# A change to a kernel

A Trainium2 kernel in raw Bass. Each change is traced through the code before it is run; then its result is given, and at the end why.

## The inputs

From the reference program:

~~~python
kernel_name = 'mk_macaron_d1_jaxref_r8_813a41'
~~~

The reference program's inputs, by name, type and shape:

~~~text
L0_attn_x: float32 [16, 512, 128]
L0_attn_Wq: float32 [128, 128]
L0_attn_bq: float32 [128]
L0_attn_Wk: float32 [128, 128]
L0_attn_bk: float32 [128]
L0_attn_Wv: float32 [128, 128]
L0_attn_bv: float32 [128]
L0_attn_Wo: float32 [128, 128]
L0_attn_bo: float32 [128]
L0_attn_head_mask: float32 [16]
L0_ffn_gate_w: float32 [8, 128]
L0_ffn_w_gate: float32 [8, 128, 176]
L0_ffn_w_up: float32 [8, 128, 176]
L0_ffn_w_down: float32 [8, 176, 128]
L0_ffn_sw_gate: float32 [128, 352]
L0_ffn_sw_up: float32 [128, 352]
L0_ffn_sw_down: float32 [352, 128]
~~~

## The kernel

This version passes the check below. Parts that the changes do not touch are left out, as marked.

~~~python
import concourse.bass as bass
from concourse import mybir
from contextlib import ExitStack
F32 = mybir.dt.float32
F32R = mybir.dt.float32r
BF16 = mybir.dt.bfloat16
ALU = mybir.AluOpType
ACT = mybir.ActivationFunctionType
AX = mybir.AxisListType
P = 128
D = 128
E, F, FS = 8, 176, 352
ROUTED, HID = E * F, E * F + FS
TILES = -(-HID // P)
RTILES = ROUTED // P
S = 512
NT = S // P
# ... lines 18 to 24 left out
PRODUCTS = ((0, 0), (0, 1), (1, 0))
# ... lines 26 to 30 left out
X_USES = ("m1", "o3", "norm", "out", "m2", "o0", "v", "x", "m3", "o1", "q", "k", "m0", "o2")
EPS = 1e-5
TOPK_EPS = 1e-20
SCALE = 2.5
# ... lines 35 to 45 left out
    def half(self, per, more=0):
        const = (self.k // 2) * per + more
        return const if isinstance(self.j, int) else self.j * per + const
    def step(self, n):
        return Turn(self.j, self.k + n)
    def of(self, dram):
        return dram[self.k] if isinstance(self.j, int) else dram[self.j * 2 + self.k]
def need(eng, sem, value):
    if isinstance(value, int) and value <= 0:
        return
    eng.wait_ge(sem, value)
# ... lines 57 to 67 left out
def setup(nc, dram, w, feed):
    with ExitStack() as ctx:
# ... lines 70 to 72 left out
        down = sb("down_full", [P, TILES, D])
        wq, wk = sb("wq_full", [P, D]), sb("wk_full", [P, D])
        wo, mask_rows = sb("wo_full", [P, D]), sb("mask_rows", [P, 1])
        selector = sb("selector_full", [PARTS * E, P])
# ... lines 77 to 82 left out
        bank = ctx.enter_context(nc.psum_tensor("p_setup", [P, S], F32))
        begin, second = Turn(0, 0), Turn(0, 1)
# ... lines 85 to 95 left out
        def _(sp):
            feed.load_in(sp, begin)
            feed.load_in(sp, second)
            sp.dma_start(w.gate_w[:], dram["gate_w_t"]).then_inc(gate_w_loaded, 16)
            sp.dma_start(w.rank[:], dram["rank"]).then_inc(rank_loaded, 16)
# ... lines 101 to 111 left out
            for dst, name in ((w.bv, "bv"), (w.bo, "bo")):
                sp.dma_start(dst[:], dram[name].rearrange("(a n) -> a n", a=1)
                             .to_broadcast([P, dram[name].shape[0]])).then_inc(attn_loaded, 16)
            sp.wait_ge(attn_loaded, 16 * 7)
        @block.tensor
        def _(pe):
            pe.wait_ge(ident_loaded, 16)
            feed.prep_transpose(pe, bank, begin)
            feed.prep_transpose(pe, bank, second)
            pe.wait_ge(gate_w_loaded, 16)
            feed.prep_logits(pe, bank, begin)
        @block.scalar
        def _(act):
# ... lines 125 to 135 left out
            feed.norm_apply(act, second)
            for n, (loaded, value, full, high, _) in enumerate(splits):
                act.wait_ge(loaded, value)
                nc.scalar.activation(high, full, ACT.Copy).then_inc(high_done, 1)
                if n == 0:
                    feed.xt_copy(act, bank, begin)
                    feed.xt_copy(act, bank, second)
# ... lines 143 to 157 left out
        def _(dve):
# ... lines 159 to 161 left out
            feed.norm_stats(dve, second)
            for part in range(3):
                feed.norm_var(dve, begin, part)
            for n, (_, _, full, high, low) in enumerate(splits):
                dve.wait_ge(high_done, n + 1)
                nc.vector.tensor_tensor(low, full, high.bitcast(F32), ALU.subtract).then_inc(low_done, 1)
                if n == 0:
# ... lines 169 to 172 left out
                    nc.vector.tensor_copy(w.selector[0:PARTS * E, :], selector[:])
                if n == 1:
                    dve.wait_ge(rank_loaded, 16)
                    for part in range(feed.EARLY_PARTS):
                        feed.route(dve, bank, begin, part)
            dve.wait_ge(attn_loaded, 16 * 7)
            nc.vector.tensor_scalar(w.wo[:], wo[:], mask_rows[:], None, ALU.mult)
            dve.wait_ge(low_done, len(splits))
class NormBuffers:
    def __init__(self, sb):
        self.stats = sb("stats", [P, NT, 6])
        self.mean_sum, self.mean_diff, self.m2 = sb("mean_sum", [P, NT]), sb("mean_diff", [P, NT]), sb("m2", [P, NT])
        self.mean, self.diff2, self.var_within = sb("mean", [P, NT]), sb("diff2", [P, NT]), sb("var_within", [P, NT])
        self.var_eps, self.rstd = sb("var_eps", [P, NT]), sb("rstd", [P, NT])
def normalisation(nc, dve, x_in, xn, n, x_in_loaded, stats_done, var_ready, rstd_ready, normed, xn_turned):
    V = nc.vector
    STEPS = 3
    def norm_stats(b):
# ... lines 191 to 193 left out
        last.then_inc(stats_done, 1)
    def norm_var(b):
        even_mean, even_m2, odd_mean, odd_m2 = (n.stats[:, :, i] for i in (1, 2, 4, 5))
        dve.wait_ge(stats_done, b.count(STEPS, 1))
        V.tensor_tensor(n.mean_sum[:], even_mean, odd_mean, ALU.add)
        V.tensor_tensor(n.mean_diff[:], even_mean, odd_mean, ALU.subtract)
        V.tensor_tensor(n.m2[:], even_m2, odd_m2, ALU.add).then_inc(stats_done, 1)
        dve.wait_ge(stats_done, b.count(STEPS, 2))
        V.tensor_scalar(n.mean[:], n.mean_sum[:], 0.5, None, ALU.mult)
        V.scalar_tensor_tensor(n.diff2[:], n.mean_diff[:], 0.25, n.mean_diff[:], ALU.mult, ALU.mult)
        V.tensor_scalar(n.var_within[:], n.m2[:], 1.0 / D, EPS, ALU.mult, ALU.add).then_inc(stats_done, 1)
        dve.wait_ge(stats_done, b.count(STEPS, 3))
        need(dve, rstd_ready, b.count(1))
        V.tensor_tensor(n.var_eps[:], n.diff2[:], n.var_within[:], ALU.add).then_inc(var_ready, 1)
    def norm_apply(b):
        dve.wait_ge(rstd_ready, b.count(1, 1))
        need(dve, xn_turned, b.count(1))
        for t in range(NT):
            last = V.tensor_scalar(xn[:, t, :], x_in[b.par][:, t, :], n.mean[:, t:t + 1],
                                   n.rstd[:, t:t + 1], ALU.subtract, ALU.mult)
        last.then_inc(normed, 1)
    return norm_stats, norm_var, norm_apply
def statistics(nc, dve, x_in, n, x_in_loaded, stats_done, var_ready, applied, steps_applied):
    V = nc.vector
    STEPS = 3
    def norm_stats(b):
# ... lines 220 to 222 left out
        last.then_inc(stats_done, 1)
    def norm_var(b):
        even_mean, even_m2, odd_mean, odd_m2 = (n.stats[:, :, i] for i in (1, 2, 4, 5))
        dve.wait_ge(stats_done, b.count(STEPS, 1))
        V.tensor_tensor(n.mean_sum[:], even_mean, odd_mean, ALU.add)
        V.tensor_tensor(n.mean_diff[:], even_mean, odd_mean, ALU.subtract)
        V.tensor_tensor(n.m2[:], even_m2, odd_m2, ALU.add).then_inc(stats_done, 1)
        dve.wait_ge(stats_done, b.count(STEPS, 2))
        need(dve, applied, b.count(steps_applied))
        V.tensor_scalar(n.mean[:], n.mean_sum[:], 0.5, None, ALU.mult)
        V.scalar_tensor_tensor(n.diff2[:], n.mean_diff[:], 0.25, n.mean_diff[:], ALU.mult, ALU.mult)
        V.tensor_scalar(n.var_within[:], n.m2[:], 1.0 / D, EPS, ALU.mult, ALU.add).then_inc(stats_done, 1)
        dve.wait_ge(stats_done, b.count(STEPS, 3))
        V.tensor_tensor(n.var_eps[:], n.diff2[:], n.var_within[:], ALU.add).then_inc(var_ready, 1)
    return norm_stats, norm_var
class AttentionFront:
    NORM_STEPS = 3
    PACK_DMA = (2 * len(PRODUCTS) + MAX_PARTS) * 16
    def __init__(self, nc, ctx, w, src):
# ... lines 242 to 245 left out
        self.x_in = pair(sb, "x_in", [P, NT, D])
        self.centred, self.xn = sb("centred", [P, NT, D]), sb("xn", [P, NT, D])
# ... lines 248 to 253 left out
        self.stats_done, self.var_ready, self.norm_step = sem("stats_done"), sem("var_ready"), sem("norm_step")
# ... lines 255 to 262 left out
    def pack_block(self, sp, b, o, c):
        part = PRODUCTS[c][o == "k"]
        sp.wait_ge((self.high_ready, self.low_ready)[part][o], b.count(1, 1))
        sp.dma_start(self.w.pack[o][b.par][c:P:STEP, :, :].bitcast(F32), (self.high, self.low)[part][o][:].bitcast(F32))\
            .then_inc(self.packed[b.par], 16)
    def clear_max_rows(self, sp, b):
        for m in range(MAX_PARTS):
            sp.dma_start(self.w.pack["q"][b.par][max_row(m):P:ROWS, :, :].bitcast(F32),
                         self.w.zero_rows[:].unsqueeze(1).to_broadcast([QUAD, NQ, S])).then_inc(self.packed[b.par], 16)
    def turn_x(self, pe, bank, b, n):
        need(pe, self.x_bank_drained, n)
        pe.wait_ge(self.norm_step, b.count(self.NORM_STEPS, self.NORM_STEPS))
        for t in range(NT):
            last = self.nc.tensor.transpose(bank[:, t * P:(t + 1) * P], self.xn[:, t, :], self.w.ident[:])
        last.then_inc(self.x_bank_filled, 1)
    def project_qk(self, pe, bank, b, weights, n):
# ... lines 279 to 281 left out
        matmul(bank[:], weights[0][:], self.xt_high[:], start=True, stop=False)
        matmul(bank[:], weights[1][:], self.xt_high[:], start=False, stop=False)
        matmul(bank[:], weights[0][:], self.xt_low[:], start=False, stop=True).then_inc(self.x_bank_filled, 1)
    def project_v(self, pe, bank, n):
        pe.wait_ge(self.x_bank_drained, n)
        for t in range(NT):
            last = self.nc.tensor.matmul(bank[:, t * P:(t + 1) * P], self.xt[:, t * P:(t + 1) * P], self.w.wv[:],
                                         start=True, stop=True)
        last.then_inc(self.x_bank_filled, 1)
    def x_copy(self, act, bank, b, n):
        act.wait_ge(self.x_bank_filled, n + 1)
        need(act, self.xt_low_ready, b.count(1))
        self.nc.scalar.activation(self.xt[:], bank[:], ACT.Copy).then_inc(self.x_bank_drained, 1)
# ... lines 295 to 297 left out
    def operand(self, act, bank, b, o, bias, n):
        act.wait_ge(self.x_bank_filled, n + 1)
        need(act, self.low_ready[o], b.count(1))
        self.nc.scalar.activation(self.full[o][:], bank[:], ACT.Identity, bias=bias[:])\
# ... lines 302 to 307 left out
    def centre(self, pool, b):
        per_row = self.norm.mean[:].unsqueeze(2).to_broadcast([P, NT, D])
        pool.wait_ge(self.var_ready, b.count(1, 1))
        self.nc.gpsimd.tensor_tensor(self.centred[:], self.x_in[b.par][:], per_row, ALU.subtract)\
            .then_inc(self.norm_step, 1)
    def root(self, pool, b):
        pool.wait_ge(self.var_ready, b.count(1, 1))
        self.nc.gpsimd.tensor_tensor(self.norm.rstd[:], self.norm.var_eps[:], self.w.minus_half[:, 0:NT], ALU.pow)\
            .then_inc(self.norm_step, 1)
    def scale(self, pool, b, turned):
        per_row = self.norm.rstd[:].unsqueeze(2).to_broadcast([P, NT, D])
        pool.wait_ge(self.norm_step, b.count(self.NORM_STEPS, 2))
        need(pool, self.x_bank_filled, turned)
        self.nc.gpsimd.tensor_tensor(self.xn[:], self.centred[:], per_row, ALU.mult).then_inc(self.norm_step, 1)
    def x_rest(self, pool, b):
        pool.wait_ge(self.xt_high_ready, b.count(1, 1))
        self.nc.gpsimd.tensor_tensor(self.xt_low[:], self.xt[:], self.xt_high[:].bitcast(F32),
                                     ALU.subtract).then_inc(self.xt_low_ready, 1)
    def operand_low(self, pool, b, o):
        pool.wait_ge(self.high_ready[o], b.count(1, 1))
        self.nc.gpsimd.tensor_tensor(self.low[o][:], self.full[o][:], self.high[o][:].bitcast(F32), ALU.subtract)\
            .then_inc(self.low_ready[o], 1)
    def values(self, dve, bank, b, n):
        w = self.w
        dve.wait_ge(self.x_bank_filled, n + 1)
        self.nc.vector.tensor_tensor(w.values[b.par][:, :, :, 0:HD],
                                     bank[:].rearrange("p (t h d) -> p t h d", t=NT, d=HD),
                                     w.bv[:].rearrange("p (h d) -> p h d", d=HD).unsqueeze(1)
                                     .to_broadcast([P, NT, HEADS, HD]), ALU.add).then_inc(self.x_bank_drained, 1)
class FeedBuffers:
    def __init__(self, nc, ctx):
# ... lines 339 to 341 left out
        self.x_in = pair(sb, "x_in", [P, NT, D])
        self.xn = pair(sb, "xn", [P, NT, D])
# ... lines 344 to 346 left out
        self.moment = {n: sb(n, [P, NT2]) for n in
                       ("mean_sum", "mean_diff", "m2", "mean", "diff2", "var_within", "var_eps", "rstd", "shift")}
        self.small = {n: sb(n, [P, NT2, E]) for n in
                      ("z", "tanh", "first_ranks", "first", "z2", "is_second", "second_ranks", "second",
                       "chosen", "denominator", "exps", "inverse", "scores", "picked", "combine", "rest")}
        self.one = {n: sb(n, [P, NT2]) for n in
                    ("top", "first_rank", "top2", "second_rank", "total", "total_inv", "sum2", "sum2_eps", "sum2_inv")}
        self.combine_parts = sb("combine_parts", [P, NT2, PARTS * E], BF16)
class Feed:
    ROUTE_PARTS = (2, 3, 3, 3, 4, 3, 4, 4)
    ROUTE_STEPS = sum(ROUTE_PARTS)
    EARLY_PARTS = 4
    STATS_STEPS = 4
    def __init__(self, nc, ctx, name, w, buffers, src):
        self.nc, self.w = nc, w
        sem = lambda n: ctx.enter_context(nc.semaphore(f"{name}_{n}"))
        pair = lambda make, n, *a: [make(f"{n}{i}", *a) for i in range(2)]
        self.x_in, self.xn, self.xt = buffers.x_in, buffers.xn, buffers.xt
        self.xt_high, self.xt_low, self.stats = buffers.xt_high, buffers.xt_low, buffers.stats
        self.moment, self.small, self.one = buffers.moment, buffers.small, buffers.one
        self.combine_parts = buffers.combine_parts
        self.x_in_loaded = pair(sem, "x_in_loaded")
        self.stats_done, self.var_ready, self.rstd_ready = sem("stats_done"), sem("var_ready"), sem("rstd_ready")
        self.shift_ready = sem("shift_ready")
        self.normed, self.xn_turned, self.xt_copied = sem("normed"), sem("xn_turned"), sem("xt_copied")
        self.xt_high_ready, self.xt_low_ready = sem("xt_high_ready"), sem("xt_low_ready")
        self.logits_ready, self.z_ready, self.tanh_ready = sem("logits_ready"), sem("z_ready"), sem("tanh_ready")
# ... lines 374 to 379 stand in the diff
    def prep_transpose(self, pe, bank, b):
        pe.wait_ge(self.normed, b.count(1, 1))
        if b.par == 0:
            need(pe, self.combine_copied, b.half(1))
        else:
            pe.wait_ge(self.xt_copied, b.count(1))
        for t in range(NT):
            last = self.nc.tensor.transpose(bank[:, t * P:(t + 1) * P], self.xn[b.par][:, t, :], self.w.ident[:])
        last.then_inc(self.xn_turned, 1)
    def prep_logits(self, pe, bank, b):
        pe.wait_ge(self.xt_copied, b.count(1, 2))
        for t in range(2 * NT):
            half, cols = t // NT, slice(t % NT * P, (t % NT + 1) * P)
            last = self.nc.tensor.matmul(bank[:, t * E:(t + 1) * E], self.xt[half][:, cols],
                                    self.w.gate_w[:], start=True, stop=True)
        last.then_inc(self.logits_ready, 1)
    def norm_apply(self, act, b):
        act.wait_ge(self.shift_ready, b.half(1, 1))
        need(act, self.xn_turned, b.count(1, -1))
        for t in range(NT):
            at = b.par * NT + t
            last = self.nc.scalar.activation(self.xn[b.par][:, t, :], self.x_in[b.par][:, t, :], ACT.Identity,
                                        bias=self.moment["shift"][:, at:at + 1], scale=self.moment["rstd"][:, at:at + 1])
        last.then_inc(self.normed, 1)
    def xt_copy(self, act, bank, b):
        act.wait_ge(self.xn_turned, b.count(1, 1))
        need(act, self.logits_ready, b.half(1))
        need(act, self.xt_low_ready, b.count(1, -1))
        self.nc.scalar.activation(self.xt[b.par][:], bank[:], ACT.Copy).then_inc(self.xt_copied, 1)
# ... lines 409 to 417 stand in the diff
        self.nc.gpsimd.tensor_tensor(self.moment["rstd"][:], self.moment["var_eps"][:], self.w.minus_half[:],
                                ALU.pow).then_inc(self.rstd_ready, 1)
    def xt_rest(self, pool, b):
        pool.wait_ge(self.xt_high_ready, b.count(1, 1))
        self.nc.gpsimd.tensor_tensor(self.xt_low[b.par][:], self.xt[b.par][:], self.xt_high[b.par][:].bitcast(F32),
                                ALU.subtract).then_inc(self.xt_low_ready, 1)
    def norm_stats(self, dve, b):
        V = self.nc.vector
        dve.wait_ge(self.x_in_loaded[b.par], b.half(16, 16))
# ... lines 427 to 460 stand in the diff
            done[0] += 1
            dve.wait_ge(self.route_step, b.half(self.ROUTE_STEPS, done[0]))
# ... lines 463 to 509 stand in the diff
    NT2 = 2 * NT
    with ExitStack() as ctx:
        sb = lambda n, shape, dt=F32: ctx.enter_context(nc.sbuf_tensor(f"{name}_{n}", shape, dt))
        pb = lambda n, shape=(P, S): ctx.enter_context(nc.psum_tensor(f"{name}_{n}", list(shape), F32))
        sem = lambda n: ctx.enter_context(nc.semaphore(f"{name}_{n}"))
        pair = lambda make, n, *a: [make(f"{n}{i}", *a) for i in range(2)]
        x_res = pair(sb, "x_res", [P, NT, D])
        x_out = pair(sb, "x_out", [P, NT, D])
        combine_t = sb("combine_t", [P, 2, S], BF16)
        silu = pair(sb, "silu", [P, S])
        gated = pair(sb, "gated", [P, S])
        hidden = [sb(f"hidden{i}", [P, S]) for i in range(RING)]
        hid_high = [sb(f"hid_high{i}", [P, S], F32R) for i in range(RING)]
        hid_low = [sb(f"hid_low{i}", [P, S], F32R) for i in range(RING)]
        yt = sb("yt", [P, S])
        p_gate, p_up = pair(pb, "p_gate"), pair(pb, "p_up")
        p_spread = pb("p_spread")
        p_y = pair(pb, "p_y")
        p_prep = pb("p_prep")
        x_res_loaded, stored = pair(sem, "x_res_loaded"), pair(sem, "stored")
        zeroed = sem("zeroed")
        gate_ready, up_ready, spread_ready = sem("gate_ready"), sem("up_ready"), sem("spread_ready")
        silu_ready, gated_ready, weighted_ready = sem("silu_ready"), sem("gated_ready"), sem("weighted_ready")
        high_ready, low_ready, down_done = sem("high_ready"), sem("low_ready"), sem("down_done")
        y_copied, y_turned, out_ready = sem("y_copied"), sem("y_turned"), sem("out_ready")
        xt_high, xt_low = feed.xt_high, feed.xt_low
        xt_low_ready, combine_turned, combine_copied = feed.xt_low_ready, feed.combine_turned, feed.combine_copied
# ... lines 537 to 546 left out
        def _(sp):
            def batch(b, first, last):
# ... lines 549 to 562 left out
                if not first:
# ... lines 564 to 572 left out
        def _(pe):
# ... lines 574 to 577 left out
            def prep_combine(b):
                pe.wait_ge(feed.route_step, b.half(feed.ROUTE_STEPS, feed.ROUTE_STEPS))
                out = p_prep[:].bitcast(BF16)
                for t in range(NT2):
                    last = nc.tensor.transpose(out[0:PARTS * E, t * P:(t + 1) * P],
# ... lines 583 to 592 left out
            def spread(b):
                need(pe, weighted_ready, b.count(RTILES))
                pe.wait_ge(combine_copied, b.half(1, 1))
# ... lines 596 to 609 left out
            def batch(b, first, last):
                pe.wait_ge(xt_low_ready, b.count(1, 1))
                for f in range(TILES):
# ... lines 613 to 615 left out
                    elif not first:
                        down(b.step(-1), TILES + f - LAG)
                    if f == (1 if first else 0):
                        if first:
                            prep_combine(b)
                        spread(b)
                    if f == 4 and not first:
                        final_transpose(b.step(-1))
                    if followed(b) and b.par == 0:
                        if f == 8:
                            feed.prep_transpose(pe, p_prep, b.step(2))
                        if f == 11:
                            feed.prep_transpose(pe, p_prep, b.step(3))
                    if followed(b) and b.par == 1:
                        if f == 0:
                            feed.prep_logits(pe, p_prep, b.step(1))
# ... lines 632 to 634 left out
            def front_piece(at):
                c, d = following
                if at == 10:
                    pe.wait_ge(combine_copied, NB // 2)
                    front.turn_x(pe, p_prep, c, 0)
                if at == 15:
                    front.project_qk(pe, p_prep, c, w.wq, 1)
                if at == 17:
                    front.project_qk(pe, p_prep, c, w.wk, 2)
                if at == 18:
                    front.project_v(pe, p_prep, 3)
                if at == 20:
                    front.turn_x(pe, p_prep, d, 4)
                if at == 25:
                    front.project_qk(pe, p_prep, d, w.wq, 5)
                if at == 26:
                    front.project_qk(pe, p_prep, d, w.wk, 6)
# ... lines 652 to 658 left out
        def _(act):
            def combine_copy(b):
                act.wait_ge(combine_turned, b.half(1, 1))
                need(act, spread_ready, b.count(1))
                nc.scalar.activation(combine_t[0:PARTS * E, :, :].rearrange("p b s -> p (b s)"),
                                     p_prep[:].bitcast(BF16)[0:PARTS * E, :], ACT.Copy).then_inc(combine_copied, 1)
# ... lines 665 to 676 left out
                nc.scalar.activation(hid_high[s][0:n, :], hidden[s][0:n, :], ACT.Copy).then_inc(high_ready, 1)
            def y_copy(b):
                act.wait_ge(down_done, b.count(TILES, TILES))
                need(act, y_turned, b.count(1))
                nc.scalar.activation(yt[:], p_y[b.par][:], ACT.Copy).then_inc(y_copied, 1)
            def batch(b, first, last):
                for f in range(TILES):
                    silu_tile(b, f)
                    if first and f == 1:
                        combine_copy(b)
                    if f > 0:
                        high_tile(b, f - 1)
                    elif not first:
                        high_tile(b.step(-1), TILES - 1)
                    if f == 3 and not first:
                        y_copy(b.step(-1))
                    if f == 5 and not last:
                        need(act, up_ready, b.step(1).count(TILES, -TILES))
                        feed.xt_split(act, b.step(1))
                    if followed(b) and b.par == 0:
                        if f == 6:
                            feed.norm_apply(act, b.step(2))
                        if f == 8:
                            feed.norm_apply(act, b.step(3))
                        if f == 9:
                            feed.xt_copy(act, p_prep, b.step(2))
                        if f == 12:
# ... lines 704 to 710 stand in the diff
            def front_piece(at):
                c, d = following
                if at == 11:
                    front.x_copy(act, p_prep, c, 0)
                if at == 12:
                    front.x_split(act, 0)
                if at == 16:
                    front.operand(act, p_prep, c, "q", w.bq, 1)
                if at == 17:
                    front.operand_high(act, c, "q", 1)
                if at == 18:
                    front.operand(act, p_prep, c, "k", w.bk, 2)
                if at == 19:
                    front.operand_high(act, c, "k", 2)
                if at == 21:
                    front.x_copy(act, p_prep, d, 4)
                if at == 22:
                    front.x_split(act, 4)
                if at == 25:
                    front.operand(act, p_prep, d, "q", w.bq, 5)
                if at == 26:
                    front.operand_high(act, d, "q", 5)
                if at == 27:
                    front.operand(act, p_prep, d, "k", w.bk, 6)
            feed.tanh(act, Turn(0, 0))
            all_batches(act, batch)
            high_tile(Turn(0, NB - 1), TILES - 1)
# ... lines 738 to 741 left out
        def _(pool):
            def low_tile(b, f):
                n, s = width(f), slot(b, f)
                pool.wait_ge(high_ready, b.count(TILES, f + 1))
                nc.gpsimd.tensor_tensor(hid_low[s][0:n, :], hidden[s][0:n, :],
                                        hid_high[s][0:n, :].bitcast(F32), ALU.subtract).then_inc(low_ready, 1)
            def batch(b, first, last):
                for f in range(TILES):
                    if f > 0:
                        low_tile(b, f - 1)
                    elif not first:
# ... lines 753 to 758 left out
            def front_piece(at):
# ... lines 760 to 764 left out
                if at == 8:
                    front.scale(pool, c, 0)
# ... lines 767 to 772 left out
                if at == 16:
                    front.scale(pool, d, 1)
# ... lines 775 to 788 left out
        def _(dve):
            V = nc.vector
            def gated_tile(b, f):
                n, s = width(f), slot(b, f)
                dve.wait_ge(silu_ready, b.count(TILES, f + 1))
                dve.wait_ge(up_ready, b.count(TILES, f + 1))
                if f < RTILES:
                    out = gated[f % 2]
                else:
                    need(dve, low_ready, b.count(TILES, f + 1 - RING))
                    out = hidden[s]
                V.tensor_tensor(out[0:n, :], silu[f % 2][0:n, :], p_up[f % 2][0:n, :], ALU.mult).then_inc(gated_ready, 1)
            def weighted_tile(b, f):
                dve.wait_ge(gated_ready, b.count(TILES, f + 1))
                dve.wait_ge(spread_ready, b.count(1, 1))
                need(dve, low_ready, b.count(TILES, f + 1 - RING))
                V.tensor_tensor(hidden[slot(b, f)][:], gated[f % 2][:], p_spread[:], ALU.mult).then_inc(weighted_ready, 1)
            def residual(b):
                dve.wait_ge(y_turned, b.count(1, 1))
                dve.wait_ge(x_res_loaded[b.par], b.half(16, 16))
                need(dve, stored[b.par], b.half(16))
                V.scalar_tensor_tensor(x_out[b.par][:], p_y[b.par][:].rearrange("p (t d) -> p t d", d=D), 0.5,
                                       x_res[b.par][:], ALU.mult, ALU.add).then_inc(out_ready, 1)
            def batch(b, first, last):
                for f in range(TILES):
                    if 0 < f <= RTILES:
                        weighted_tile(b, f - 1)
                    gated_tile(b, f)
                    if f == 5 and not first:
                        residual(b.step(-1))
                    if followed(b) and b.par == 0:
# ... lines 820 to 831 stand in the diff
                if at == 2:
                    front_stats(c)
                if at == 3:
                    front_var(c)
                if at == 11:
                    front_stats(d)
                if at == 13:
                    front_var(d)
                if at == 19:
                    front.values(dve, p_prep, c, 3)
            if front:
                front_stats, front_var = statistics(nc, dve, front.x_in, front.norm, front.x_in_loaded,
                                                    front.stats_done, front.var_ready, front.norm_step,
                                                    front.NORM_STEPS)
            for part in range(feed.EARLY_PARTS, len(feed.ROUTE_PARTS)):
                feed.route(dve, p_prep, Turn(0, 0), part)
            all_batches(dve, batch)
            residual(Turn(0, NB - 1))
def attention(nc, w, front, feed, src, dst):
    UNITS = NQ * NT
    AHEAD = 8
    PAIRS = 2 * UNITS
    RING = 4 * QUAD
    MAX_DMA = MAX_PARTS * 16
    MAX_SPLIT = MAX_PARTS
    inv_sqrt = 1.0 / HD ** 0.5
    with ExitStack() as ctx:
        sb = lambda n, shape, dt=F32: ctx.enter_context(nc.sbuf_tensor(f"attn_{n}", shape, dt))
        pb = lambda n, shape=(P, S): ctx.enter_context(nc.psum_tensor(f"attn_{n}", list(shape), F32))
        sem = lambda n: ctx.enter_context(nc.semaphore(f"attn_{n}"))
        pair = lambda make, n, *a: [make(f"{n}{i}", *a) for i in range(2)]
        x_res = pair(sb, "x_res", [P, NT, D])
        x_bias = sb("x_bias", [P, NT, D])
        x_out = pair(sb, "x_out", [P, NT, D])
# ... lines 866 to 869 left out
        exps = [sb(f"exps{i}", [P, 2, S]) for i in range(RING // 2)]
        o_raw = pair(sb, "o_raw", [P, S])
        sums_inv = sb("sums_inv", [P, NT, QUAD])
        o_norm = sb("o_norm", [P, NT, D])
# ... lines 874 to 891 left out
        def uses(b, name):
            at = X_USES.index(name)
            missing = [(k, X_USES.index(u)) for k, names in absent.items() for u in names]
# ... lines 895 to 942 left out
        def _(pe):
# ... lines 944 to 966 left out
            def times_values(b, u):
# ... lines 968 to 971 left out
                if u == 0:
                    first_batch = isinstance(b.j, int) and b.k == 0
                    pe.wait_ge(x_bank_drained, FIRST_USES.index("v") + 1 if first_batch
                               else uses(b.step(-1), "v") + 1)
                for h in range(QUAD):
                    last = nc.tensor.matmul(p_o[h * COLS:(h + 1) * COLS, :],
                                            values[b.par][:, t, g * QUAD + h, :],
                                            exps[(2 * u + h // 2) % len(exps)][:, h % 2, :], start=t == 0, stop=t == NT - 1,
# ... lines 980 to 1024 left out
            def pieces(b, u, is_first, is_last):
# ... lines 1026 to 1035 left out
                if u == 5:
                    turn_max(b, 2, uses(b, "m2"))
# ... lines 1038 to 1055 left out
                if u == 14:
                    if is_last:
                        pe.wait_ge(feed.z_ready, 1)
# ... lines 1059 to 1081 left out
        def _(act):
# ... lines 1083 to 1087 left out
            def exponential(b, n):
                act.wait_ge(exp_tile, b.count(PAIRS, n + 1))
                need(act, pv_done, b.count(UNITS, (n - len(exps)) // 2 + 1))
                nc.scalar.activation(exps[n % len(exps)][:], score_bank("exp", b, n)[:], ACT.Exp, scale=inv_sqrt)\
# ... lines 1092 to 1117 left out
            def pieces(b, u, half, is_first):
# ... lines 1119 to 1128 left out
                if now == (5, 1):
                    copy_max(b, 2, uses(b, "m2"))
# ... lines 1131 to 1156 left out
        def _(pool):
            G = nc.gpsimd
            def split_max(b, g, turned):
# ... lines 1160 to 1162 left out
                G.tensor_tensor(out[:, 0, :, :], neg_max[g % 2][:], w.zeros[:], ALU.add).then_inc(max_split, 1)
                pool.wait_ge(max_split, b.count(MAX_SPLIT * NQ, MAX_SPLIT * g + 1))
                G.tensor_tensor(out[:, 1, :, :], neg_max[g % 2][:], out[:, 0, :, :].bitcast(F32), ALU.subtract)\
# ... lines 1166 to 1172 left out
            def add_bias(b, drained):
                pool.wait_ge(x_res_loaded[b.par], b.half(16, 16))
                need(pool, x_bank_drained, drained)
                G.tensor_tensor(x_bias[:], x_res[b.par][:], w.bo[:].unsqueeze(1).to_broadcast([P, NT, D]),
                                ALU.add).then_inc(bias_ready, 1)
            def batch(b, is_first, is_last):
# ... lines 1179 to 1183 left out
                if there(e):
                    front.centre(pool, e)
                    front.root(pool, e)
                    front.scale(pool, e, 5 if is_first else uses(a, "x") + 1)
                split_max(b, 2, uses(a, "m0") + 1 if not is_first else FIRST_USES.index("m0") + 1)
                add_bias(b, 0 if is_first else uses(b, "out") + 1)
                pack_max(b, 2, uses(b, "m2") + 1)
# ... lines 1191 to 1196 left out
                if there(c):
                    split_max(c, 0, uses(b, "m2") + 1)
# ... lines 1199 to 1206 left out
            pack_max(begin, 0, FIRST_USES.index("m0") + 1)
            every_batch(pool, batch)
        @block.vector
        def _(dve):
            V = nc.vector
            norm_stats, norm_var = statistics(nc, dve, front.x_in, front.norm, front.x_in_loaded,
                                              front.stats_done, front.var_ready, front.norm_step,
                                              front.NORM_STEPS)
            def take_max(b, u, half):
# ... lines 1216 to 1221 left out
                V.tensor_reduce(neg_max[g % 2][:, j:j + 2, t], score_bank("max", b, n)[:], AX.X, ALU.max,
# ... lines 1223 to 1226 left out
            def normalise(b, g, n):
                quads = p_x[:].rearrange("p (t h c) -> p t h c", t=NT, c=COLS)
                dve.wait_ge(x_bank_filled, n + 1)
                V.reciprocal(sums_inv[:], quads[:, :, :, HD]).then_inc(sums_inverted, 1)
                dve.wait_ge(sums_inverted, b.count(NQ, g + 1))
                out = o_norm[:, :, g * QUAD * HD:(g + 1) * QUAD * HD].rearrange("p t (h d) -> p t h d", d=HD)
                V.tensor_tensor(out, quads[:, :, :, 0:HD], sums_inv[:].unsqueeze(3)
                                .to_broadcast([P, NT, QUAD, HD]), ALU.mult).then_inc(x_bank_drained, 1)
            def residual(b, n):
# ... lines 1236 to 1238 left out
                V.tensor_tensor(x_out[b.par][:], p_x[:].rearrange("p (t d) -> p t d", d=D), x_bias[:],
                                ALU.add).then_inc(x_bank_drained, 1)
# ... lines 1241 to 1250 left out
            def feed_pieces(now):
# ... lines 1252 to 1256 left out
                if now in steps:
                    feed.norm_var(dve, following[0], steps[now])
                if now[0] in (12, 13):
                    feed.route(dve, p_x, following[0], 2 * (now[0] - 12) + now[1])
            def pieces(b, now, is_first):
                a, c, e = b.step(-1), b.step(1), b.step(2)
                if there(e):
                    if now == (2, 0):
                        norm_stats(e)
                    if now == (3, 0):
                        norm_var(e)
# ... lines 1268 to 1287 left out
class Weights:
    def __init__(self, nc, ctx):
# ... lines 1290 to 1292 left out
        self.down = both("down", [P, TILES, D])
        self.wq, self.wk = both("wq", [P, D]), both("wk", [P, D])
        self.wv, self.wo = sb("wv", [P, D]), sb("wo", [P, D])
        self.bq, self.bk, self.bv, self.bo = sb("bq", [P, 1]), sb("bk", [P, 1]), sb("bv", [P, D]), sb("bo", [P, D])
        self.gate_w = sb("gate_w", [P, E])
        self.rank = sb("rank", [P, NT, E])
# ... lines 1299 to 1305 left out
def program(nc, dram, out):
    after_ffn = nc.dram_tensor("after_ffn", [NB * S, D], F32, kind="Internal").ap()
    after_attn = nc.dram_tensor("after_attn", [NB * S, D], F32, kind="Internal").ap()
# ... lines 1309 to 1314 left out
        feed = Feed(nc, ctx, "ffn1", w, buffers, x)
# ... lines 1316 to 1320 left out
def kernel(**inputs):
# ... lines 1322 to 1333 left out
    arrays["rank"] = np.ascontiguousarray(np.broadcast_to(np.arange(E, 0, -1, dtype=np.float32), (P, NT, E)))
    tile_units = P // E
    units = lambda a: a.reshape(E, -1, RTILES, tile_units, a.shape[-1])
    by_tile = lambda a: units(a.transpose(0, 2, 1)[:, None]).transpose(4, 2, 0, 3, 1).reshape(D, ROUTED)
    arrays |= {"w_gate": by_tile(data["w_gate"]), "w_up": by_tile(data["w_up"]),
               "w_down": data["w_down"].reshape(E, RTILES, tile_units, D).transpose(0, 2, 1, 3).reshape(P, RTILES, D)}
    expert = np.arange(P) // tile_units
    arrays["selector"] = (np.arange(PARTS * E)[:, None] % E == expert[None, :]).astype(np.float32)
# ... lines 1342 to 1345 left out
    out = nc.dram_tensor("out", (NB, S, D), F32, kind="ExternalOutput").ap()
# ... lines 1347 to 1349 left out
~~~

## The check

Each version is built for the chip and then run in the instruction-level simulator with its race detector on. The run must end, and the outputs must be finite and agree with the reference within bounds. A version can fail by a data race, a semaphore race, a deadlock, NaN or inf, wrong values, a read of memory that it has not written, or a refusal by the build. The simulator fills memory that was never written with NaN and refuses most reads of bytes that still belong to an earlier tile.

## Change 1, to the kernel above

~~~diff
--- before.py
+++ after.py
@@ -374,6 +374,19 @@
         self.route_step = sem("route_step")
         self.combine_turned, self.combine_copied = sem("combine_turned"), sem("combine_copied")
         self.src_b = src.rearrange("(b p t) d -> b p t d", p=P, t=NT)
+    WIDE_IN_BANK = {"z": 1, "z2": 2, "is_second": 3, "second": 4, "chosen": 5, "tanh": 6, "combine": 2, "rest": 1}
+    NARROW_IN_BANK = ("first_rank", "second_rank", "total_inv", "sum2", "sum2_inv",
+                      "mean_sum", "m2", "mean", "var_within")
+    def wide(self, name, bank):
+        if bank is None or name not in self.WIDE_IN_BANK:
+            return self.small[name][:]
+        at = self.WIDE_IN_BANK[name] * 2 * NT * E
+        return bank[:, at:at + 2 * NT * E].rearrange("p (t e) -> p t e", e=E)
+    def narrow(self, name, bank):
+        if bank is None or name not in self.NARROW_IN_BANK:
+            return (self.one[name] if name in self.one else self.moment[name])[:]
+        at = 7 * 2 * NT * E + self.NARROW_IN_BANK.index(name) * 2 * NT
+        return bank[:, at:at + 2 * NT]
     def load_in(self, sp, b):
         need(sp, self.normed, b.count(1, -1))
         sp.dma_start(self.x_in[b.par][:], b.of(self.src_b)).then_inc(self.x_in_loaded[b.par], 16)
@@ -409,9 +422,9 @@
     def xt_split(self, act, b):
         act.wait_ge(self.xt_copied, b.count(1, 1))
         self.nc.scalar.activation(self.xt_high[b.par][:], self.xt[b.par][:], ACT.Copy).then_inc(self.xt_high_ready, 1)
-    def tanh(self, act, b):
+    def tanh(self, act, b, kept=None):
         act.wait_ge(self.z_ready, b.half(1, 1))
-        self.nc.scalar.activation(self.small["tanh"][:], self.small["z"][:], ACT.Tanh, scale=0.5).then_inc(self.tanh_ready, 1)
+        self.nc.scalar.activation(self.wide("tanh", kept), self.wide("z", kept), ACT.Tanh, scale=0.5).then_inc(self.tanh_ready, 1)
     def rstd_duo(self, pool, b):
         pool.wait_ge(self.var_ready, b.half(1, 1))
         need(pool, self.normed, b.count(1))
@@ -427,34 +440,37 @@
         for t in range(NT):
             last = V.bn_stats(self.stats[:, b.par * NT + t, :], self.x_in[b.par][:, t, :])
         last.then_inc(self.stats_done, 1)
-    def norm_var(self, dve, b, part):
-        V, m = self.nc.vector, self.moment
+    def norm_var(self, dve, b, part, kept=None):
+        V, m = self.nc.vector, lambda name: self.narrow(name, kept)
         even_mean, even_m2, odd_mean, odd_m2 = (self.stats[:, :, i] for i in (1, 2, 4, 5))
         if part == 0:
             dve.wait_ge(self.stats_done, b.half(self.STATS_STEPS, 2))
-            V.tensor_tensor(m["mean_sum"][:], even_mean, odd_mean, ALU.add)
-            V.tensor_tensor(m["mean_diff"][:], even_mean, odd_mean, ALU.subtract)
-            V.tensor_tensor(m["m2"][:], even_m2, odd_m2, ALU.add).then_inc(self.stats_done, 1)
+            if kept is not None:
+                need(dve, self.combine_copied, b.half(1))
+            V.tensor_tensor(m("mean_sum"), even_mean, odd_mean, ALU.add)
+            V.tensor_tensor(m("mean_diff"), even_mean, odd_mean, ALU.subtract)
+            V.tensor_tensor(m("m2"), even_m2, odd_m2, ALU.add).then_inc(self.stats_done, 1)
         if part == 1:
             dve.wait_ge(self.stats_done, b.half(self.STATS_STEPS, 3))
             need(dve, self.shift_ready, b.half(1))
-            V.tensor_scalar(m["mean"][:], m["mean_sum"][:], 0.5, None, ALU.mult)
-            V.scalar_tensor_tensor(m["diff2"][:], m["mean_diff"][:], 0.25, m["mean_diff"][:], ALU.mult, ALU.mult)
-            V.tensor_scalar(m["var_within"][:], m["m2"][:], 1.0 / D, EPS, ALU.mult, ALU.add
+            V.tensor_scalar(m("mean"), m("mean_sum"), 0.5, None, ALU.mult)
+            V.scalar_tensor_tensor(m("diff2"), m("mean_diff"), 0.25, m("mean_diff"), ALU.mult, ALU.mult)
+            V.tensor_scalar(m("var_within"), m("m2"), 1.0 / D, EPS, ALU.mult, ALU.add
                             ).then_inc(self.stats_done, 1)
             dve.wait_ge(self.stats_done, b.half(self.STATS_STEPS, 4))
             need(dve, self.rstd_ready, b.half(1))
-            V.tensor_tensor(m["var_eps"][:], m["diff2"][:], m["var_within"][:], ALU.add).then_inc(self.var_ready, 1)
+            V.tensor_tensor(m("var_eps"), m("diff2"), m("var_within"), ALU.add).then_inc(self.var_ready, 1)
         if part == 2:
             dve.wait_ge(self.rstd_ready, b.half(1, 1))
             need(dve, self.normed, b.count(1))
-            V.scalar_tensor_tensor(m["shift"][:], m["mean"][:], -1.0, m["rstd"][:], ALU.mult, ALU.mult
+            V.scalar_tensor_tensor(m("shift"), m("mean"), -1.0, m("rstd"), ALU.mult, ALU.mult
                                    ).then_inc(self.shift_ready, 1)
-    def route(self, dve, bank, b, part):
-        V, one = self.nc.vector, self.one
-        per_token = lambda a: a[:].unsqueeze(2).to_broadcast([P, 2 * NT, E])
+    def route(self, dve, bank, b, part, kept=None):
+        V = self.nc.vector
+        wide, narrow = (lambda name: self.wide(name, kept)), (lambda name: self.narrow(name, kept))
+        per_token = lambda a: a.unsqueeze(2).to_broadcast([P, 2 * NT, E])
         logits = bank[:, 0:2 * NT * E].rearrange("p (t e) -> p t e", e=E)
-        z, rank = self.small["z"], self.w.rank[:, 0:1, :].to_broadcast([P, 2 * NT, E])
+        z, rank = wide("z"), self.w.rank[:, 0:1, :].to_broadcast([P, 2 * NT, E])
         done = [sum(self.ROUTE_PARTS[:part])]
         def step(instruction):
             instruction.then_inc(self.route_step, 1)
@@ -463,47 +479,47 @@
         if part == 0:
             dve.wait_ge(self.logits_ready, b.half(1, 1))
             need(dve, self.tanh_ready, b.half(1))
-            step(V.tensor_reduce(one["top"][:], logits, AX.X, ALU.max))
-            V.tensor_tensor(z[:], logits, per_token(one["top"]), ALU.subtract).then_inc(self.z_ready, 1)
+            step(V.tensor_reduce(narrow("top"), logits, AX.X, ALU.max))
+            V.tensor_tensor(z, logits, per_token(narrow("top")), ALU.subtract).then_inc(self.z_ready, 1)
             dve.wait_ge(self.z_ready, b.half(1, 1))
-            step(V.scalar_tensor_tensor(self.small["first_ranks"][:], z[:], 0.0, rank, ALU.is_equal, ALU.mult))
+            step(V.scalar_tensor_tensor(wide("first_ranks"), z, 0.0, rank, ALU.is_equal, ALU.mult))
         if part == 1:
-            step(V.tensor_reduce(one["first_rank"][:], self.small["first_ranks"][:], AX.X, ALU.max))
-            step(V.tensor_tensor(self.small["first"][:], rank, per_token(one["first_rank"]), ALU.is_equal))
-            step(V.scalar_tensor_tensor(self.small["z2"][:], self.small["first"][:], -3e38, z[:], ALU.mult, ALU.add))
+            step(V.tensor_reduce(narrow("first_rank"), wide("first_ranks"), AX.X, ALU.max))
+            step(V.tensor_tensor(wide("first"), rank, per_token(narrow("first_rank")), ALU.is_equal))
+            step(V.scalar_tensor_tensor(wide("z2"), wide("first"), -3e38, z, ALU.mult, ALU.add))
         if part == 2:
-            step(V.tensor_reduce(one["top2"][:], self.small["z2"][:], AX.X, ALU.max))
-            step(V.tensor_tensor(self.small["is_second"][:], self.small["z2"][:], per_token(one["top2"]), ALU.is_equal))
-            step(V.tensor_tensor(self.small["second_ranks"][:], self.small["is_second"][:], rank, ALU.mult))
+            step(V.tensor_reduce(narrow("top2"), wide("z2"), AX.X, ALU.max))
+            step(V.tensor_tensor(wide("is_second"), wide("z2"), per_token(narrow("top2")), ALU.is_equal))
+            step(V.tensor_tensor(wide("second_ranks"), wide("is_second"), rank, ALU.mult))
         if part == 3:
-            step(V.tensor_reduce(one["second_rank"][:], self.small["second_ranks"][:], AX.X, ALU.max))
-            step(V.tensor_tensor(self.small["second"][:], rank, per_token(one["second_rank"]), ALU.is_equal))
-            step(V.tensor_tensor(self.small["chosen"][:], self.small["first"][:], self.small["second"][:], ALU.add))
+            step(V.tensor_reduce(narrow("second_rank"), wide("second_ranks"), AX.X, ALU.max))
+            step(V.tensor_tensor(wide("second"), rank, per_token(narrow("second_rank")), ALU.is_equal))
+            step(V.tensor_tensor(wide("chosen"), wide("first"), wide("second"), ALU.add))
         if part == 4:
             dve.wait_ge(self.tanh_ready, b.half(1, 1))
-            step(V.tensor_scalar(self.small["denominator"][:], self.small["tanh"][:], -1.0, 1.0, ALU.mult, ALU.add))
-            step(V.reciprocal(self.small["inverse"][:], self.small["denominator"][:]))
-            step(V.scalar_tensor_tensor(self.small["exps"][:], self.small["tanh"][:], 1.0, self.small["inverse"][:],
+            step(V.tensor_scalar(wide("denominator"), wide("tanh"), -1.0, 1.0, ALU.mult, ALU.add))
+            step(V.reciprocal(wide("inverse"), wide("denominator")))
+            step(V.scalar_tensor_tensor(wide("exps"), wide("tanh"), 1.0, wide("inverse"),
                                         ALU.add, ALU.mult))
-            step(V.tensor_reduce(one["total"][:], self.small["exps"][:], AX.X, ALU.add))
+            step(V.tensor_reduce(narrow("total"), wide("exps"), AX.X, ALU.add))
         if part == 5:
-            step(V.reciprocal(one["total_inv"][:], one["total"][:]))
-            step(V.tensor_tensor(self.small["scores"][:], self.small["exps"][:], per_token(one["total_inv"]), ALU.mult))
-            step(V.tensor_tensor(self.small["picked"][:], self.small["scores"][:], self.small["chosen"][:], ALU.mult))
+            step(V.reciprocal(narrow("total_inv"), narrow("total")))
+            step(V.tensor_tensor(wide("scores"), wide("exps"), per_token(narrow("total_inv")), ALU.mult))
+            step(V.tensor_tensor(wide("picked"), wide("scores"), wide("chosen"), ALU.mult))
         parts = [self.combine_parts[:, :, i * E:(i + 1) * E] for i in range(PARTS)]
-        cw, rest = self.small["combine"], self.small["rest"]
+        cw, rest = wide("combine"), wide("rest")
         if part == 6:
-            step(V.tensor_reduce(one["sum2"][:], self.small["picked"][:], AX.X, ALU.add))
-            step(V.tensor_scalar(one["sum2_eps"][:], one["sum2"][:], TOPK_EPS, None, ALU.add))
-            step(V.reciprocal(one["sum2_inv"][:], one["sum2_eps"][:]))
-            step(V.scalar_tensor_tensor(cw[:], self.small["picked"][:], SCALE, per_token(one["sum2_inv"]),
+            step(V.tensor_reduce(narrow("sum2"), wide("picked"), AX.X, ALU.add))
+            step(V.tensor_scalar(narrow("sum2_eps"), narrow("sum2"), TOPK_EPS, None, ALU.add))
+            step(V.reciprocal(narrow("sum2_inv"), narrow("sum2_eps")))
+            step(V.scalar_tensor_tensor(cw, wide("picked"), SCALE, per_token(narrow("sum2_inv")),
                                         ALU.mult, ALU.mult))
         if part == 7:
             need(dve, self.combine_turned, b.half(1))
-            step(V.tensor_copy(parts[0], cw[:]))
-            step(V.tensor_tensor(rest[:], cw[:], parts[0], ALU.subtract))
-            step(V.tensor_copy(parts[1], rest[:]))
-            step(V.tensor_tensor(parts[2], rest[:], parts[1], ALU.subtract))
+            step(V.tensor_copy(parts[0], cw))
+            step(V.tensor_tensor(rest, cw, parts[0], ALU.subtract))
+            step(V.tensor_copy(parts[1], rest))
+            step(V.tensor_tensor(parts[2], rest, parts[1], ALU.subtract))
 def ffn(nc, name, w, feed, src, dst, front=None):
     LAG = 3
     RING = 4
@@ -704,7 +720,7 @@
                             feed.xt_copy(act, p_prep, b.step(3))
                     if followed(b) and b.par == 1:
                         if f == 3:
-                            feed.tanh(act, b.step(1))
+                            feed.tanh(act, b.step(1), p_prep)
                         if f == 12:
                             combine_copy(b.step(1))
                     front_piece(front_slot(b, f))
@@ -820,12 +836,12 @@
                         if f < 2:
                             feed.norm_stats(dve, b.step(2 + f))
                         if f in (2, 3):
-                            feed.norm_var(dve, b.step(2), f - 2)
+                            feed.norm_var(dve, b.step(2), f - 2, p_prep)
                         if f == 5:
-                            feed.norm_var(dve, b.step(2), 2)
+                            feed.norm_var(dve, b.step(2), 2, p_prep)
                     if followed(b) and b.par == 1:
                         if 2 <= f < 2 + len(feed.ROUTE_PARTS):
-                            feed.route(dve, p_prep, b.step(1), f - 2)
+                            feed.route(dve, p_prep, b.step(1), f - 2, p_prep)
                     front_piece(front_slot(b, f))
             def front_piece(at):
                 c, d = following
~~~

### Trace

1. The diff, in order.
- New `WIDE_IN_BANK`, `NARROW_IN_BANK`, `wide` and `narrow`: eight wide and nine narrow names get columns of a PSUM bank when a bank is passed.
- `tanh(..., kept)`: ScalarE's input `z` and output `tanh` may lie in the bank.
- `norm_var(..., kept)`: `mean_sum`, `m2`, `mean`, `var_within` may lie in the bank; a new wait on `combine_copied` in part 0.
- `route(..., kept)`: operands renamed through the two helpers.
- Call sites in `ffn`: `tanh`, `norm_var` for parts 0, 1, 2, and `route` pass `p_prep`.

2. Bank capacity. `p_prep = pb("p_prep")` has shape `(P, S)`, dtype F32, S = 512: 512 columns of 4 bytes, 2 KiB, exactly one bank. Constants: NT = 512 / 128 = 4 and E = 8, so a wide value takes 2 * 4 * 8 = 64 columns and a narrow one takes 8.

3. Wide placement. `at = self.WIDE_IN_BANK[name] * 2 * NT * E` gives z and rest 64:128, z2 and combine 128:192, is_second 192:256, second 256:320, chosen 320:384, tanh 384:448. Logits hold 0:64. All are inside 512, and no simultaneous pair overlaps except the two shared slots, taken in step 5.

4. Narrow placement. `at = 7 * 2 * NT * E + index * 2 * NT` is 448 + 8 * index. first_rank 448, second_rank 456, total_inv 464, sum2 472, sum2_inv 480, mean_sum 488, m2 496, mean 504. `mean` ends at 512, the end of the tensor. Index 8 is `var_within`: 448 + 64 = 512, so the slice is `bank[:, 512:520]`. Does the tuple really have nine names? First line: first_rank, second_rank, total_inv, sum2, sum2_inv, five names; second line: mean_sum, m2, mean, var_within, four names. Nine names need 72 columns and 64 remain. The slice lies wholly past the row of `p_prep`.

5. Shared slots. `rest` overwrites z in part 7. The readers of z are ScalarE's tanh and the part 0 and 1 instructions. Part 4 has `dve.wait_ge(self.tanh_ready, b.half(1, 1))`, and each `step` waits on its own `route_step`, so both are finished. `combine` overwrites z2 in part 6, after the part 2 readers had their steps waited on. Both reuses are ordered.

6. Is the bad slice reached? `narrow` falls back to SBUF only when `bank is None` or the name is absent from the tuple. In `ffn`, for `followed(b) and b.par == 0` at f in (2, 3), `feed.norm_var(dve, b.step(2), f - 2, p_prep)` passes a bank. At f = 3, part = 1, and `V.tensor_scalar(m("var_within"), m("m2"), ...)` writes columns 512:520; then `V.tensor_tensor(m("var_eps"), m("diff2"), m("var_within"), ALU.add)` reads them. The setup calls have no `kept`, so they use SBUF. The first even batch with a follower thus names the range. The definition of `followed` is left out, but batches must be followed for the norm of pair 1 to be computed in this phase at all.

7. Where would those bytes be? The ffn takes p_gate 2, p_up 2, p_spread 1, p_y 2, p_prep 1, eight banks, all of PSUM. A tensor of one bank per partition cannot carry column 512; the Trainium skill says, on PSUM and SBUF operands, that a pattern running past a row's end goes on along the same partition into whatever follows. If `p_prep` is the last bank there is nothing after it in the partition's 16 KiB. Whether slicing is checked when it is traced or the access is checked later, the defect is an access beyond the tensor.

8. Can VectorE take the moved operands? The limit is one tensor input from PSUM per instruction. z: logits in PSUM, `top` in SBUF. z2: `first` in SBUF, z in PSUM. is_second: z2 in PSUM, top2 in SBUF. chosen: first in SBUF, second in PSUM. exps: tanh in PSUM, inverse in SBUF. scores, picked and combine each pair one SBUF with one PSUM. rest: cw in PSUM, parts[0] bf16 in SBUF. var_eps: diff2 in SBUF. shift: mean in PSUM, rstd in SBUF. diff2 reads mean_diff twice, both in SBUF. Every count is at most one, and all PSUM outputs are F32. GpSimd's `rstd_duo` reads `var_eps`, which stays in SBUF.

9. Does any other writer of the bank cross the moments? The new part 0 wait on `combine_copied` orders them after the previous copy out. `prep_transpose` for `b.step(2)` waits on `normed`, which follows `shift_ready`, so `mean` has been read. For odd batches, `prep_logits` writes 0:64 and route starts on `logits_ready`; `prep_combine` needs all of `route_step`.

10. Do ScalarE and VectorE meet in the bank? `tanh` waits only for `z_ready`, then reads 64:128 and writes 384:448 of `p_prep`. Meanwhile VectorE goes on in part 1 to write first_rank, read z and write z2, with no wait on `tanh_ready` until part 4. Bytes are disjoint or read-read, yet it is one bank and the same quadrants, which the Trainium skill calls a collision for any two engines. This is a second fault.

11. Ranking. The range 512:520 is fixed by constants and is named while the program is constructed, whatever the schedule, so it is met before any bank conflict between `tanh` and `route`. The forecast is an out-of-bounds access for `var_within` in `norm_var` part 1; a refusal worded as a build error is the nearest alternative, the bank conflict the next.

Verdict before the run: it reads memory that it has not written, or goes out of bounds (chance of passing: 3 in 100).

### Result

The version was refused by the build.

~~~text
IndexError: slice (Some(512), Some(520), None) for dimension 1 is out of range [0, 512] for [128, 512]
  line 839, in batch: feed.norm_var(dve, b.step(2), f - 2, p_prep)
  line 458, in norm_var: V.tensor_scalar(m("var_within"), m("m2"), 1.0 / D, EPS, ALU.mult, ALU.add
  line 444, in <lambda>: V, m = self.nc.vector, lambda name: self.narrow(name, kept)
  line 389, in narrow: return bank[:, at:at + 2 * NT]
~~~

## Trying a fix

Step 4 found it: the message's 512 and 520 are the slice for `var_within`, index 8, and 512 the width of `p_prep`. Eight slots must serve nine names, so `var_within` reuses that of `first_rank`, live only in `route`. Step 10's overlap with `tanh` is ordered too.

~~~diff
--- before.py
+++ after.py
@@ -386,5 +386,5 @@
         if bank is None or name not in self.NARROW_IN_BANK:
             return (self.one[name] if name in self.one else self.moment[name])[:]
-        at = 7 * 2 * NT * E + self.NARROW_IN_BANK.index(name) * 2 * NT
+        at = 7 * 2 * NT * E + self.NARROW_IN_BANK.index(name) % E * 2 * NT
         return bank[:, at:at + 2 * NT]
     def load_in(self, sp, b):
@@ -424,5 +424,8 @@
         self.nc.scalar.activation(self.xt_high[b.par][:], self.xt[b.par][:], ACT.Copy).then_inc(self.xt_high_ready, 1)
     def tanh(self, act, b, kept=None):
-        act.wait_ge(self.z_ready, b.half(1, 1))
+        if kept is None:
+            act.wait_ge(self.z_ready, b.half(1, 1))
+        else:
+            act.wait_ge(self.route_step, b.half(self.ROUTE_STEPS, self.ROUTE_PARTS[0]))
         self.nc.scalar.activation(self.wide("tanh", kept), self.wide("z", kept), ACT.Tanh, scale=0.5).then_inc(self.tanh_ready, 1)
     def rstd_duo(self, pool, b):
@@ -485,4 +488,6 @@
             step(V.scalar_tensor_tensor(wide("first_ranks"), z, 0.0, rank, ALU.is_equal, ALU.mult))
         if part == 1:
+            if kept is not None:
+                dve.wait_ge(self.tanh_ready, b.half(1, 1))
             step(V.tensor_reduce(narrow("first_rank"), wide("first_ranks"), AX.X, ALU.max))
             step(V.tensor_tensor(wide("first"), rank, per_token(narrow("first_rank")), ALU.is_equal))
~~~

The index now wraps at E = 8, so every slice ends by column 512, and the shared slot's two values live in different batches. The new waits keep ScalarE and VectorE apart in the bank. The main risk is a deadlock: VectorE now waits for `tanh` at f == 3, but `weighted_tile(b, 2)`, which `high_tile` likely needs before `tanh`, comes earlier there. A fault in the left-out lines could still show. Chance of passing: 85 in 100.

The patched version passed the check.

The pass confirms that no slice leaves the bank and that the added waits do not deadlock here; it was not run on a chip. The patch cures the refusal. The `route_step` and `tanh_ready` waits address step 10's overlap, but no run tested them alone. They give up overlap of `tanh` with part 1 of `route`. That `high_tile` waits for `weighted_tile` rests on left-out lines, as "likely" says.

## Why change 1 failed

The deciding rule is that a slice must lie within the tensor's shape when it is taken; it comes from the message. Before the change, `norm_var` kept `var_within` in an SBUF tensor of its own, so no column of the bank had to be found for it. `tanh` and `z` were in SBUF too, which kept ScalarE out of the bank while `route` ran.

On a chip. The build refuses this version, so no program exists and nothing reaches a chip.

The trace in hindsight. Steps 4 and 6 reached the cause exactly. Step 7 did not settle the classification: "Whether slicing is checked when it is traced or the access is checked later, the defect is an access beyond the tensor." It left open when the check acts, and step 11 then forecast an out-of-bounds access and ranked a build refusal second, although it had just said the range is "named while the program is constructed". The printed `narrow` shows a Python slice with constant bounds on a tensor of known shape, evaluated before the instruction that would use it exists. A complaint at that point is a refusal by the build, and the simulator has nothing to run.

Step 10's second fault, ScalarE's `tanh` and VectorE's `route` in one bank with no order between `tanh` and part 1 of `route`, was never run by itself. The Trainium skill's rule on PSUM bank collisions supports it. The patched version keeps both values in the bank and orders the two engines: `tanh` starts after part 0 of `route`, and part 1 starts after `tanh`. Its pass does not show whether the check would have objected without that order.

To carry over. When named values are packed into one PSUM bank by index, multiply out the last index and compare its end with the tensor's width. If a constant slice overruns that width, ask when the slice is evaluated: here it was refused during the build, before any access could run.
